# A change to a kernel

A Trainium2 kernel in raw Bass. Each change is traced through the code before it is run; then its result is given, and at the end why.

## The inputs

From the reference program:

~~~python
kernel_name = 'mk_flamingo_gated_d2_seqx_r4_7be636'
~~~

The reference program's inputs, by name, type and shape:

~~~text
x: float32 [16, 112, 256]
ctx_1024: float32 [16, 375, 256]
mask_BxS2_ik0: int32 [16, 375]
g_xattn: float32 [2]
g_ffn: float32 [2]
L0_xattn_ln_t_g: float32 [256]
L0_xattn_ln_t_b: float32 [256]
L0_xattn_ln_a_g: float32 [256]
L0_xattn_ln_a_b: float32 [256]
L0_xattn_Wq: float32 [256, 256]
L0_xattn_bq: float32 [256]
L0_xattn_Wk: float32 [256, 256]
L0_xattn_bk: float32 [256]
L0_xattn_Wv: float32 [256, 256]
L0_xattn_bv: float32 [256]
L0_xattn_ln_p_g: float32 [256]
L0_xattn_ln_p_b: float32 [256]
L0_ffn_router_DE: float32 [256, 8]
L0_ffn_w1_eDF: float32 [8, 256, 704]
L0_ffn_w3_eDF: float32 [8, 256, 704]
L0_ffn_w2_eFD: float32 [8, 704, 256]
L0_ffn_ws1_DF: float32 [256, 704]
L0_ffn_ws3_DF: float32 [256, 704]
L0_ffn_ws2_FD: float32 [704, 256]
L1_xattn_w1_w: float32 [256, 256]
L1_xattn_w1_b: float32 [256]
L1_xattn_w2_w: float32 [256, 512]
L1_xattn_w2_b: float32 [256]
L1_ffn_Wr: float32 [256, 8]
L1_ffn_rb: float32 [8]
L1_ffn_W1: float32 [8, 256, 512]
L1_ffn_W2: float32 [8, 512, 256]
L1_ffn_W3: float32 [8, 256, 512]
L1_ffn_Ws1: float32 [256, 512]
L1_ffn_Ws2: float32 [512, 256]
L1_ffn_Ws3: float32 [256, 512]
~~~

## The kernel

This version passes the check below. Parts that the changes do not touch are left out, as marked.

~~~python
from contextlib import ExitStack
import concourse.bass as bass
from concourse import mybir
F32 = mybir.dt.float32
I32 = mybir.dt.int32
B16 = mybir.dt.bfloat16
ACT = mybir.ActivationFunctionType
ALU = mybir.AluOpType
AX_X = mybir.AxisListType.X
P = 128
NB, T, S, D = 16, 112, 375, 256
KD = D // P
SJ = 3
SR = S // SJ
SPLIT = 112
KV1 = 8
YR = 4
FR = 8
LOADS = ({3: 0, 6: 1, 9: 2, 12: 3}, {0: 0, 2: 1, 5: 2, 7: 3, 9: 4, 11: 5, 13: 6, 15: 7})
DRAIN = NB - 1
ROOT = ((0.703952253, 0.703952253 * 2.38924456), (0.5 * (1.0 + 3.2e-7), 1.5 * (1.0 + 3.2e-7)))
E = 8
SCALE = D ** -0.5
EPS = 1e-5
BIG = 3.0e38
GT = 4
GN = GT * T
FIRST, LAST = -4, NB + 5
VECTORS, SMALL = 6, 11
class Layer:
    def __init__(self, n, F, K, parts, by_dve):
        self.n, self.F, self.K = n, F, K
        self.FC = -(-F // P)
        self.parts, self.width = parts, P // parts
        self.tiles = -(-(NB * T * K // self.width + E - 1) // parts)
        self.steps = NB * T // self.width
        self.by_dve, self.by_act = range(1, by_dve + 1), range(by_dve + 1, parts)
        self.halves = -(-F // 512)
        self.FH = F // self.halves
        self.early = NB // GT - 1
        self.row = D + 1 - n
        self.loop_hi = 4 + (self.tiles - 4) // 4 * 4
    def half(self, c):
        return self.rows(c) <= P // 2
    def rows(self, c):
        return min(P, self.F - c * P)
LAYERS = (Layer(0, 704, 1, 1, 0), Layer(1, 512, 2, 4, 2))
class Arena:
    def __init__(self, *parts):
        self.parts = [[t, a, b] for t, a, b in parts]
    def take(self, *shape):
        n = 1
        for s in shape:
# ... lines 54 to 67 left out
class Count:
    def __init__(self, sem, start=0):
        self.sem, self.start = sem, start
    def at(self, value):
        return value + self.start if self.start else value
class Steps:
    def __init__(self, count):
        self.sem, self.n, self.base = count.sem if count else None, 0, 0
    def one(self):
        self.n += 1
        return 1
    def total(self):
        return self.n if isinstance(self.base, int) else self.base + self.n
def kv_slot(l, b):
    return b % 4 if l.n == 0 else (2, 3, 4, 0, 1, 5, 6, 7)[b % KV1]
def read_order(l):
    return (1, 2, 0, 3) if l.n == 0 else (1, 0, 2, 3)
def ups(l, g, c):
    return g * (l.FC - l.half(l.FC - 1)) + c + 1
def due(value):
    return not isinstance(value, int) or value > 0
def upto(value, most):
    return min(value, most) if isinstance(value, int) else value
def has(b, n=NB):
    return not isinstance(b, int) or 0 <= b < n
def tile_of(t, b):
    return t[0:T, bass.ds(b, 1), :].rearrange("p a d -> p (a d)")
def flamingo(nc, x, ctx, mask, g_xattn, g_ffn, ln_t_g, ln_t_b, ln_a_g, ln_a_b, Wq, bq, Wk, bk, Wv, bv, ln_p_g,
# ... lines 96 to 101 left out
    with stack:
        def sb(name, cols, dt=F32):
            return stack.enter_context(nc.sbuf_tensor(name, [P, cols], dt))
        def sem(name):
            return stack.enter_context(nc.semaphore(name))
        yg = [nc.dram_tensor(f"returned{l.n}", [NB * T * l.K + l.tiles * P, D], F32, kind="Internal").ap()
              for l in LAYERS]
        mask_rows = nc.dram_tensor("mask_rows", [NB, S], F32, kind="Internal").ap()
        xn_rows = [nc.dram_tensor(f"xn_rows{l.n}", [NB, T, l.row], F32, kind="Internal").ap() for l in LAYERS]
        WCOLS = LAYERS[0].F * 4 * E + LAYERS[0].FC * D * E
        W = sb("expert_weights", WCOLS)
        xs_t = sb("x_stream", NB * D)
        xnT_t = sb("xn_turned", KD * NB * T)
        R = sb("work", 7936)
        KT = sb("layer_constants", 1792)
        fixed = sb("fixed", 800)
        ints = sb("ints", 184, I32)
        ps = stack.enter_context(nc.psum_tensor("ps", [P, 8, 512], F32))
        xs = xs_t[:, :].rearrange("p (b d) -> p b d", b=NB)
        xnT = xnT_t[:, :].rearrange("p (k n) -> p k n", k=KD)
        def expert_views(l):
            n13 = E * 4 * l.F
            gu = W[:, 0:n13].rearrange("p (e m k f) -> p e m k f", e=E, m=2, k=KD)
            back = W[:, n13:n13 + E * l.FC * D].rearrange("p (e c d) -> p e c d", e=E, c=l.FC)
            return gu, back
# ... lines 127 to 133 left out
        before = f.take(T // 2).bitcast(B16)
# ... lines 135 to 150 left out
        token_w = f.take(NB, 2)
        tile_expert = ints[:, 0:120]
        slot_token, slot_dest = ints[:, 120:152], ints[:, 152:184]
        kept = {}
        def both_layers(name, l, total):
            if name not in kept:
                kept[name] = sem(name)
            return Count(kept[name], total * l.n)
        def one_layer(kind, name, l):
            return Count(sem(f"{kind}{l.n}_{name}"))
# ... lines 161 to 164 left out
        A, B = [], []
        for l in LAYERS:
# ... lines 167 to 280 left out
            m.ntile, m.cum, m.cum2 = sar.take(E), sar.take(E), sar.take(E)
            m.posf = sar.take(NB * l.K)
            m.tlf, m.pmf = sar.take(NB * l.K), sar.take(NB * l.K)
            m.found, m.parts = sar.take(l.tiles), sar.take(2 * l.tiles)
            m.slotf, m.second = sar.take(l.tiles), sar.take(l.tiles)
            m.tile_no, m.texp = sar.take(l.tiles * l.parts), sar.take(l.tiles * l.parts)
            m.padf, m.padz = sar.take(l.tiles), sar.take(l.tiles)
            m.pad_i = sar.take(l.tiles).bitcast(I32)
            m.colf = sar.take(P // 2).bitcast(B16)
            m.bank_no = sar.take(NB * l.K // 2).bitcast(B16)
            m.token_no = sar.take(1)
            m.tcmp = sar.take(l.tiles * l.parts, E)
            m.rev_i, m.thr_i, m.tile_i, m.bank_i, m.token_i = (sar.take(n).bitcast(I32)
                                                               for n in (E, l.steps, l.tiles * l.parts, NB * l.K, 1))
            m.col_i = m.tcmp.rearrange("p a b -> p (a b)")[:, 0:P].bitcast(I32)
            if l.n == 0:
                m.g = [R[:, 2688:2688 + l.row], *(KT[:, 448 + u * l.row:448 + (u + 1) * l.row] for u in range(3))]
# ... lines 298 to 322 left out
            m.late_done = one_layer("f", "late_done", l)
            m.weights_in = one_layer("f", "weights_in", l)
            m.shared_in = one_layer("f", "shared_in", l)
            m.back_in = one_layer("f", "back_in", l)
# ... lines 327 to 330 left out
            m.disp_pe = both_layers("f_disp_pe", l, 1)
            m.disp_ready = both_layers("f_disp_ready", l, 1)
            m.lk_ready = both_layers("f_lk_ready", l, 1)
            m.gate_ready = both_layers("f_gate_ready", l, 1)
            m.own_dve = one_layer("f", "own_dve", l)
            m.tab_ready = both_layers("f_tab_ready", l, 1)
            m.tab_done = both_layers("f_tab_done", l, 1)
# ... lines 338 to 400 left out
        DMAS = [3 + (l.F % P > 0) for l in LAYERS]
        def attention_left(eng, l):
            a = A[l.n]
            eng.wait_ge(a.final_read.sem, a.final_read.at(NB))
            eng.wait_ge(a.logits_ready.sem, a.logits_ready.at(NB))
            eng.wait_ge(a.xnT_ready.sem, a.xnT_ready.at(NB))
            if l.n == 0:
                eng.wait_ge(a.x_done.sem, a.x_done.at(NB))
            eng.wait_ge(a.xb_ready.sem, a.xb_ready.at(NB))
            for s in (a.rows_out0, a.rows_out1):
                eng.wait_ge(s.sem, s.at(16 * NB // 2))
        def loop(body):
            for i in range(FIRST, LAST):
                body(i, i % 4)
        def run_tiles(eng, l, body, first):
            for i in range(first, l.tiles + 1):
                body(i, i % 4)
# ... lines 418 to 436 left out
        def store(eng, j):
            eng.dma_start(out[j:j + 1].rearrange("a t d -> t (a d)"), tile_of(xs, j)).then_inc(B[1].out_done.sem, 16)
        block = stack.enter_context(nc.Block())
        @block.sync
        def _(sp):
            a = a0 = A[0]
            def x_load(lo, hi):
                sp.dma_start(xs[0:T, lo:hi], x[lo:hi].rearrange("b t d -> t b d")).then_inc(x_in[hi.bit_length() - 2], 16)
            def ctx_load(l, b):
                if not has(b):
# ... lines 447 to 460 left out
            def mask_load(l, b):
                if not has(b):
                    return
                a = A[l.n]
                if due(b - 1):
                    sp.wait_ge(a.max_ready.sem, a.max_ready.at(b - 1))
                row = mask_rows[bass.ds(b, 1), :].rearrange("a s -> (a s)")
                mask_in = (a.mask_in0, a.mask_in1)
                sp.dma_start(a.mask_add[0:T, b % 2], row.partition_broadcast(T)).then_inc(mask_in[b % 2].sem, 16)
            def y_load(b):
                if not has(b):
                    return
                a = A[1]
                if due(b + 1 - YR):
                    sp.wait_ge(a.x2_done.sem, a.x2_done.at(b + 1 - YR))
                sp.dma_start(a.y[0:T, b % YR], yg[0][bass.ds(b * T, T), :]).then_inc(a.y_in[b % YR].sem, 16)
# ... lines 477 to 512 left out
            def experts(l):
                a, m = A[l.n], B[l.n]
                load_shared(sp, l)
                if l.n == 0:
                    for e in range(4, E - 1):
                        load_expert(sp, l, 4 * e, m.weights_in)
                if l.n == 0:
                    sp.wait_ge(m.slots_ready.sem, m.slots_ready.at(1))
# ... lines 521 to 535 left out
            def fin_load(j):
                if j >= NB:
                    return
                if j >= FR:
                    sp.wait_ge(m.fin_ready.sem, m.fin_ready.at(j - FR + 1))
                src = yg[1][0:2 * NB * T, :].rearrange("(k n) d -> n k d", k=2)[j * T:(j + 1) * T]
                sp.dma_start(m.fin[0:T, j % FR], src).then_inc(m.fin_in[j % FR].sem, 16)
# ... lines 543 to 553 left out
        def _(act):
            a0 = A[0]
            for r, v in enumerate((ln_t_b, ln_a_b, bq, bk, ln_t_g, ln_a_g)):
                act.dma_start(a0.vrow[r:r + 1], v.unsqueeze(0)).then_inc(vectors_in, 16)
            def setup(l):
                a = A[l.n]
# ... lines 560 to 587 left out
            def attention(l):
                a = A[l.n]
                def body(i, u):
                    e = LOADS[l.n].get(i, E)
                    if e < E:
                        load_expert(act, l, 4 * e, B[l.n].weights_in)
                    b = i + 2
                    if has(b):
# ... lines 596 to 690 left out
            def gates(l):
                m = B[l.n]
                act.wait_ge(m.lk_ready.sem, m.lk_ready.at(1))
                nc.scalar.activation(token_w[0:T].rearrange("p b k -> p k b")[:, 0:l.K], m.lw[0:T, 0:l.K], ACT.Sigmoid
                                     ).then_inc(m.gate_ready.sem, 1)
                if l.n == 0:
                    act.wait_ge(m.gate_ready.sem, m.gate_ready.at(1))
                    act.dma_start(xn_rows[0][:, :, D:D + 1].rearrange("b t a -> t b a"), token_w[0:T, :, 0:1],
                                  allow_slow_non_contiguous=True).then_inc(m.gates_stored.sem, 16)
            def shared(l, late=False):
                a, m = A[l.n], B[l.n]
                def group(g):
                    for c in range(l.FC):
                        n = g * l.FC + c
                        r = l.rows(c)
                        act.wait_ge(m.gate_done.sem, m.gate_done.at(n + 1))
                        if due(n - 1):
                            act.wait_ge(m.mid_ready.sem, m.mid_ready.at(n - 1))
                        nc.scalar.activation(m.silu_s[c % 2][0:r], ps[0:r, c % 2, 0:GN], ACT.Silu
                                             ).then_inc(m.silu_ready.sem, 1)
                        if g == 1:
                            if l.half(c):
                                up = ps[r:2 * r, c % 2, 0:GN]
                            else:
                                act.wait_ge(m.up_done.sem, m.up_done.at(ups(l, g, c)))
                                up = ps[0:r, 2 + c % 2, 0:GN]
                            nc.scalar.copy(m.midT_s[0:r, c], up).then_inc(m.up_copied.sem, 1)
                        if g == 1 and c == 0:
                            gates(l)
                        if (g, c) == (2, 2) and l.by_act:
                            act.wait_ge(m.slots_ready.sem, m.slots_ready.at(1))
                            copy_half(l, 0, 0)
                            copy_half(l, 0, 1)
                if late:
                    act.wait_ge(m.shared_done.sem, m.shared_done.at(l.early))
                    group(NB // GT - 1)
                    return
                act.wait_ge(a.cross_done.sem, a.cross_done.at(NB))
                act.wait_ge(a.final_done.sem, a.final_done.at(NB))
                for g in range(1, l.early):
                    group(g)
            def copy_half(l, i, half):
                m = B[l.n]
                if not l.by_act or i >= l.tiles:
                    return
                done = (m.rgate_done, m.rup_done)[half]
                copied = (m.gate_copied_a, m.up_copied_a)[half]
                if i:
                    act.wait_ge(done.sem, done.at(i))
                for c in l.by_act:
                    e = act.value_load(tile_expert[0:1, bass.ds(i * l.parts + c, 1)], min_val=0, max_val=E - 1)
                    nc.scalar.copy(m.copy_gu[c - 1][:, half].rearrange("p k f -> p (k f)"),
                                   wgu[l.n][:, bass.ds(e, 1), half].rearrange("p a k f -> p (a k f)")
                                   ).then_inc(copied.sem, 1)
            def copy_back(l, i):
                m = B[l.n]
                if not l.by_act or i >= l.tiles:
                    return
                if i:
                    act.wait_ge(m.rout_done.sem, m.rout_done.at(i))
                for c in l.by_act:
                    e = act.value_load(tile_expert[0:1, bass.ds(i * l.parts + c, 1)], min_val=0, max_val=E - 1)
                    nc.scalar.copy(m.copy_back[c - 1].rearrange("p c d -> p (c d)"),
                                   wback[l.n][:, bass.ds(e, 1)].rearrange("p a c d -> p (a c d)")
                                   ).then_inc(m.back_copied_a.sem, 1)
# ... lines 756 to 761 left out
                def turn(i, u):
                    if has(i, l.tiles):
                        act.wait_ge(m.gturn_done.sem, m.gturn_done.at(i + 1))
                        nc.scalar.copy(m.gT[:, u % 2], ps[:, 2 if i < 2 else 4, 0:KD * P].rearrange("p (k t) -> p k t", k=KD)
                                       ).then_inc(m.gT_ready.sem, 1)
# ... lines 767 to 808 left out
        def _(pe):
# ... lines 810 to 1003 left out
            def both(l, g, c, bank):
                m = B[l.n]
                r = l.rows(c)
                for k in range(KD):
                    ins = mm(ps[0:2 * r, bank, 0:GN], m.ws_mix[:, k], xnT[:, k, g * GN:(g + 1) * GN],
                             start=(k == 0), stop=(k == KD - 1))
                ins.then_inc(m.gate_done.sem, 1)
            def ranks(l):
                m = B[l.n]
                pe.wait_ge(m.disp_sel.sem, m.disp_sel.at(1))
                sel = m.both[0:T].rearrange("p b e -> p (b e)")
                mm(ps[0:T, 1, 0:NB * E], before[0:T], sel, start=True, stop=True)
                mm(ps[0:T, 3, 0:NB * E], ones_b[0:T], sel, start=True, stop=True).then_inc(m.disp_pe.sem, 1)
            def table(l):
                m = B[l.n]
                pe.wait_ge(m.mid_ready.sem, m.mid_ready.at(2 * l.FC + 1))
                pe.wait_ge(m.tab_ready.sem, m.tab_ready.at(1))
                for j in range(NB * l.K):
                    ins = mm(ps[:, 2, 0:2 * l.tiles], m.ohc[0:T, j], m.tab[0:T, j], start=(j == 0),
                             stop=(j == NB * l.K - 1))
                ins.then_inc(m.tab_done.sem, 1)
            def back(l, g, c):
                a, m = A[l.n], B[l.n]
                if c == 0 and g == 0:
                    pe.wait_ge(a.crossT_ready.sem, a.crossT_ready.at(NB))
                    pe.wait_ge(a.final_read.sem, a.final_read.at(NB))
                    pe.wait_ge(m.back_in.sem, m.back_in.at(16 * (DMAS[l.n] - 2)))
                if c == 0 and g:
                    pe.wait_ge(m.shared_read.sem, m.shared_read.at(GT * g))
# ... lines 1033 to 1085 left out
            def routed_read(l):
                m = B[l.n]
                pe.wait_ge(m.rsilu_ready.sem, m.rsilu_ready.at(l.tiles * l.halves))
                pe.wait_ge(m.rmid_ready.sem, m.rmid_ready.at(l.tiles * l.halves))
# ... lines 1090 to 1110 left out
            def routed(l):
# ... lines 1112 to 1115 left out
                def turn(i, u):
                    if has(i, l.tiles):
                        u = u % 4
                        pe.wait_ge(g_in[u].sem, g_in[u].at(16 * (i // 4 + 1)
                                                      if isinstance(i, int) else 4 * (i - u) + 16))
                        if due(i):
                            pe.wait_ge(m.gT_ready.sem, m.gT_ready.at(i))
                        bank = 2 if i < 2 else 4
                        for k in range(KD):
                            ins = nc.tensor.transpose(ps[:, bank, k * P:(k + 1) * P], m.g[u][:, k * P:(k + 1) * P], ident)
                        ins.then_inc(m.gturn_done.sem, 1)
                def half_copied(i, half):
                    nd, na = len(l.by_dve), len(l.by_act)
                    by_d, by_a = ((m.gate_copied_d, m.gate_copied_a), (m.up_copied_d, m.up_copied_a))[half]
                    pe.wait_ge(by_d.sem, by_d.at((i + 1) * nd))
                    if na:
                        pe.wait_ge(by_a.sem, by_a.at((i + 1) * na))
                def body(i, u):
# ... lines 1134 to 1169 left out
                    if has(i - 1, l.tiles):
# ... lines 1171 to 1185 left out
                        for c in range(l.FC):
                            for q in range(l.parts):
# ... lines 1188 to 1190 left out
                                else:
                                    w = wback[l.n][:, bass.ds(e, 1), c, :].rearrange("p a d -> p (a d)")
                                ins = mm(ps[lo:hi, 7, 0:D], m.midT[:, c, lo:hi], w, start=(c == 0), stop=(c == l.FC - 1))
                        ins.then_inc(m.rout_done.sem, 1)
                    if has(i, l.tiles):
# ... lines 1196 to 1213 left out
                back(l, g, l.FC - 2)
                pe.wait_ge(m.weights_in.sem, m.weights_in.at(16 * DMAS[l.n] * (E - 1 + l.n)))
                if l.n == 0:
                    pe.wait_ge(m.late_in.sem, m.late_in.at(16 * DMAS[0]))
                run_tiles(pe, l, body, 0)
            setup(LAYERS[0])
# ... lines 1220 to 1225 left out
        def _(dve):
# ... lines 1227 to 1231 left out
            def masks(a):
                dve.wait_ge(a.mask_all.sem, a.mask_all.at(16))
                v_.tensor_scalar(a.mask_f[0:NB].rearrange("b (j p) -> b j p", j=SJ),
                                 a.mask_i[0:NB].rearrange("b (p j) -> b j p", j=SJ),
                                 0.0, -BIG, ALU.is_equal, ALU.mult).then_inc(a.mask_sum.sem, 1)
            def weights_before(a):
                dve.wait_ge(vectors_ready, 1)
                dve.wait_ge(ident_ready, 5)
                dve.wait_ge(a.setup_pe.sem, a.setup_pe.at(2))
                v_.tensor_tensor(bq_c, bq_c, ps[:, 4, 0:2], ALU.add).then_inc(bias_own, 1)
                v_.tensor_tensor(bk_c, bk_c, ps[:, 4, 2:4], ALU.add).then_inc(bias_own, 1)
                dve.wait_ge(bias_own, 2)
                v_.tensor_tensor(bqbk, bq_c, bk_c, ALU.mult)
                for k in range(KD):
                    ins = v_.tensor_scalar(a.bvec[:, k], ones, ba_c[:, k:k + 1], None, ALU.mult)
                ins.then_inc(a.setup_dve.sem, 1)
            def weights_after(a):
                dve.wait_ge(small_in, 16 * SMALL)
                dve.wait_ge(tanh_ready, 1)
                v_.tensor_scalar(a.gp, a.gp, tanh_g[:, 0:1], None, ALU.mult)
                v_.tensor_scalar(a.bp, a.bp, tanh_g[:, 0:1], None, ALU.mult).then_inc(a.setup_dve.sem, 1)
                dve.wait_ge(wv_in, 16)
                dve.wait_ge(a.setup_pe.sem, a.setup_pe.at(5))
                v_.tensor_tensor(a.vbias[0:T], a.vbias[0:T], ps[0:T, 5, 0:D], ALU.add)
                for k in range(KD):
                    ins = v_.tensor_scalar(a.Wv[:, k], a.Wv[:, k], ga_c[:, k:k + 1], None, ALU.mult)
                ins.then_inc(a.setup_dve.sem, 1)
                dve.wait_ge(a.setup_dve.sem, a.setup_dve.at(3))
            def attention(l):
                a = A[l.n]
                own, chain = Steps(a.dve_own), Steps(a.dve_chain)
                tanh_a = tanh_g[0:T, l.n:l.n + 1]
                lo = 4
                def body(i, u):
# ... lines 1266 to 1274 left out
                    def newton(n):
                        if not roots or l.n == 0:
                            return
                        dve.wait_ge(chain.sem, chain.total())
                        if n % 3 == 0:
                            v_.scalar_tensor_tensor(newt, guess, -ROOT[n // 3][0], guess, ALU.mult, ALU.mult
                                                    ).then_inc(chain.sem, chain.one())
                        elif n % 3 == 1:
                            v_.tensor_tensor(newt, newt, uvar, ALU.mult).then_inc(chain.sem, chain.one())
                        else:
                            v_.scalar_tensor_tensor(rstd[:, w1, :] if n == 5 else guess, newt, ROOT[n // 3][1], guess,
                                                    ALU.add, ALU.mult).then_inc(chain.sem, chain.one())
                    newton(0)
                    b, v = i, u
                    if has(b):
                        dve.wait_ge(a.scores_done.sem, a.scores_done.at(b + 1))
                        if l.n == 1:
                            v_.tensor_reduce(smax[0:T], ps[0:T, 4, 0:S], AX_X, ALU.max).then_inc(own.sem, own.one())
                        else:
                            mask_in = (a.mask_in0, a.mask_in1)[v % 2]
# ... lines 1295 to 1307 left out
                    if has(b):
                        dve.wait_ge(own.sem, own.total())
                        v_.tensor_scalar(nbias[0:T, v:v + 1], smax[0:T], -SCALE, None, ALU.mult
                                         ).then_inc(a.max_ready.sem, 1)
                    b, v = i + 4, u
# ... lines 1313 to 1391 left out
                    if l.n == 0:
                        v_.tensor_scalar(uvar[:, 0:5], mv[:, w, 0:5, 1], EPS, None, ALU.add
                                         ).then_inc(own.sem, own.one())
                        v_.tensor_scalar(uvar[:, 5:6], mv[:, w, 5:6, 1], 1.0 + EPS, EPS * EPS, ALU.mult,
                                         ALU.add).then_inc(own.sem, own.one())
                    else:
                        v_.tensor_scalar(uvar, mv[:, w, :, 1], EPS, None, ALU.add).then_inc(own.sem, own.one())
                    dve.wait_ge(own.sem, own.total())
                    ins = v_.tensor_scalar(guess.bitcast(I32), uvar.bitcast(I32), -0.5, float(0x5f1ffff9), ALU.mult, ALU.add)
                    if l.n == 0:
                        ins.then_inc(a.guess_ready.sem, 1)
                    else:
                        ins.then_inc(chain.sem, chain.one())
                def late_shared(i):
                    for c in ((0, 1), (2,), (3, 4, 5))[i - FIRST] if i - FIRST < 3 else ():
                        middle(LAYERS[0], NB // GT - 1, c)
                    if i == FIRST + 2:
                        results(LAYERS[0], NB // GT - 1)
                def final(b, v):
# ... lines 1411 to 1417 left out
                    else:
                        v_.tensor_scalar(rinv[0:T, v:v + 1], rinv[0:T, v:v + 1], tanh_a, None, ALU.mult
                                         ).then_inc(own.sem, own.one())
                        dve.wait_ge(own.sem, own.total())
# ... lines 1422 to 1424 left out
                def tail(i, u):
                    b = i + 2
                    if l.n == 1 and has(b):
                        dve.wait_ge(a.xpart_done.sem, a.xpart_done.at(b + 1))
                        dve.wait_ge(a.xb_ready.sem, a.xb_ready.at(b + 1))
                        v_.scalar_tensor_tensor(tile_of(xs, b), ps[0:T, 7, D:2 * D], tanh_a, tile_of(xs, b), ALU.mult,
                                                ALU.add).then_inc(a.xpart_read.sem, 1)
                loop(body)
            def results(l, g):
                m = B[l.n]
                tanh_f = tanh_g[0:T, 2 + l.n:3 + l.n]
                if g < l.early:
                    dve.wait_ge(m.shared_done.sem, m.shared_done.at(g + 1))
                for j in (read_order(l) if g == l.early - 1 else range(GT)):
                    xt = tile_of(xs, g * GT + j)
                    if g >= l.early:
                        dve.wait_ge(m.late_done.sem, m.late_done.at(j + 1))
                    v_.scalar_tensor_tensor(xt, ps[0:T, 4 + j, 0:D], tanh_f, xt, ALU.mult, ALU.add
                                            ).then_inc(m.shared_read.sem, 1)
            def middle(l, g, c):
                m = B[l.n]
                n = g * l.FC + c
                r = l.rows(c)
                dve.wait_ge(m.silu_ready.sem, m.silu_ready.at(n + 1))
                if (g, c) == (2, 0):
                    dve.wait_ge(m.shared_done.sem, m.shared_done.at(2))
                if not l.half(c):
                    dve.wait_ge(m.up_done.sem, m.up_done.at(ups(l, g, c)))
                up = ps[r:2 * r, c % 2, 0:GN] if l.half(c) else ps[0:r, 2 + c % 2, 0:GN]
                v_.tensor_tensor(m.midT_s[0:r, c], m.silu_s[c % 2][0:r], up, ALU.mult
                                 ).then_inc(m.mid_ready.sem, 1)
            def dispatch(l):
                a, m = A[l.n], B[l.n]
                own = Steps(m.own_dve)
                attention_left(dve, l)
                def be(v):
                    return v[0:T].rearrange("p b e -> p (b e)")
                def over_e(v):
                    return v.unsqueeze(2).to_broadcast([T, NB, E])
                def over_b(v):
                    return v.unsqueeze(1).to_broadcast([T, NB, E])
                (v_.tensor_tensor(m.sel[0:T], logits[0:T], over_b(rb_bc[0:T]), ALU.add) if l.n else
                v_.tensor_copy(m.sel[0:T], logits[0:T])).then_inc(own.sem, own.one())
                dve.wait_ge(own.sem, own.total())
                for k in range(l.K):
                    oh = (m.oh0, m.oh1)[k]
                    v_.tensor_reduce(m.mx[0:T], m.sel[0:T], AX_X, ALU.max).then_inc(own.sem, own.one())
                    dve.wait_ge(own.sem, own.total())
                    v_.tensor_tensor(m.eq[0:T], m.sel[0:T], over_e(m.mx[0:T]), ALU.is_equal
# ... lines 1474 to 1479 left out
                    dve.wait_ge(own.sem, own.total())
                    v_.tensor_reduce(m.mx[0:T], m.eq[0:T], AX_X, ALU.max).then_inc(own.sem, own.one())
                    dve.wait_ge(own.sem, own.total())
                    v_.tensor_tensor(oh[0:T], m.eq[0:T], over_e(m.mx[0:T]), ALU.is_equal).then_inc(own.sem, own.one())
# ... lines 1484 to 1488 left out
                    dve.wait_ge(own.sem, own.total())
                    v_.tensor_reduce(m.lk[0:T, k], m.acc[0:T], AX_X, ALU.add).then_inc(own.sem, own.one())
                    dve.wait_ge(own.sem, own.total())
                if l.K == 1:
# ... lines 1493 to 1498 left out
                v_.tensor_copy(m.thr[0:T], m.thr_i[0:T]).then_inc(own.sem, own.one())
                v_.tensor_copy(m.tile_no[0:T], m.tile_i[0:T]).then_inc(own.sem, own.one())
                v_.tensor_copy(m.bank_no[0:T], m.bank_i[0:T]).then_inc(own.sem, own.one())
                v_.tensor_copy(m.token_no[0:T], m.token_i[0:T]).then_inc(own.sem, own.one())
# ... lines 1503 to 1522 left out
                results(l, 0)
                count = src[0:T, NB - 1].unsqueeze(2).to_broadcast([T, E, l.steps])
                v_.tensor_tensor(m.cmp[0:T], count, m.thr[0:T].unsqueeze(1).to_broadcast([T, E, l.steps]),
                                 ALU.is_gt).then_inc(own.sem, own.one())
                dve.wait_ge(own.sem, own.total())
                v_.tensor_reduce(m.ntile[0:T], m.cmp[0:T], AX_X, ALU.add).then_inc(own.sem, own.one())
                dve.wait_ge(own.sem, own.total())
                v_.tensor_copy(m.cum[0:T], m.ntile[0:T]).then_inc(own.sem, own.one())
                dve.wait_ge(own.sem, own.total())
                c1, c2 = m.cum, m.cum2
                d = 1
                while d < E:
                    v_.tensor_copy(c2[0:T, 0:d], c1[0:T, 0:d]).then_inc(own.sem, own.one())
                    v_.tensor_tensor(c2[0:T, d:E], c1[0:T, d:E], c1[0:T, 0:E - d], ALU.add).then_inc(own.sem, own.one())
                    dve.wait_ge(own.sem, own.total())
                    c1, c2 = c2, c1
                    d *= 2
                v_.tensor_tensor(c2[0:T], c1[0:T], m.ntile[0:T], ALU.subtract).then_inc(own.sem, own.one())
                dve.wait_ge(own.sem, own.total())
                v_.tensor_scalar(c2[0:T], c2[0:T], float(l.width), None, ALU.mult).then_inc(own.sem, own.one())
                dve.wait_ge(own.sem, own.total())
                v_.tensor_tensor(dst[0:T], src[0:T], tot, ALU.subtract).then_inc(own.sem, own.one())
                dve.wait_ge(own.sem, own.total())
                v_.tensor_tensor(src[0:T], dst[0:T], m.rank[0:T], ALU.add).then_inc(own.sem, own.one())
                dve.wait_ge(own.sem, own.total())
                v_.tensor_tensor(dst[0:T], src[0:T], over_b(c2[0:T]), ALU.add).then_inc(own.sem, own.one())
                dve.wait_ge(own.sem, own.total())
                for k in range(l.K):
                    oh = (m.oh0, m.oh1)[k]
                    v_.tensor_tensor(m.eq[0:T], oh[0:T], dst[0:T], ALU.mult).then_inc(own.sem, own.one())
                    dve.wait_ge(own.sem, own.total())
                    v_.tensor_reduce(m.posf[0:T].rearrange("p (b k) -> p b k", k=l.K)[:, :, k], m.eq[0:T], AX_X, ALU.add
                                     ).then_inc(own.sem, own.one())
                    dve.wait_ge(own.sem, own.total())
                nt = l.tiles * l.parts
                v_.tensor_tensor(m.tcmp[0:T], m.tile_no[0:T].unsqueeze(2).to_broadcast([T, nt, E]),
                                 c1[0:T].unsqueeze(1).to_broadcast([T, nt, E]), ALU.is_ge).then_inc(own.sem, own.one())
                dve.wait_ge(own.sem, own.total())
                v_.tensor_reduce(m.texp[0:T], m.tcmp[0:T], AX_X, ALU.add).then_inc(own.sem, own.one())
                dve.wait_ge(own.sem, own.total())
                v_.tensor_scalar(tile_expert[0:T, 0:nt], m.texp[0:T], float(E - 1), None, ALU.min
                                 ).then_inc(m.disp_ready.sem, 1)
                n = NB * l.K
                def per_slot(v, w):
                    return v.unsqueeze(2).to_broadcast([T, n, w])
                def per_row(v, w):
                    return v.unsqueeze(1).to_broadcast([T, n, w])
                v_.tensor_scalar(m.padz[0:T], m.tile_no[0:T, 0:l.tiles], 1.0, float(P), ALU.add, ALU.mult).then_inc(own.sem, own.one())
                dve.wait_ge(own.sem, own.total())
                hi, lo = m.tab[0:T, :, 0:l.tiles], m.tab[0:T, :, l.tiles:2 * l.tiles]
                v_.tensor_tensor(hi, per_slot(m.posf[0:T], l.tiles), per_row(m.padz[0:T], l.tiles), ALU.is_ge
                                 ).then_inc(own.sem, own.one())
                dve.wait_ge(own.sem, own.total())
                v_.tensor_reduce(m.tlf[0:T], hi, AX_X, ALU.add).then_inc(own.sem, own.one())
                dve.wait_ge(own.sem, own.total())
                v_.scalar_tensor_tensor(m.pmf[0:T], m.tlf[0:T], -float(P), m.posf[0:T], ALU.mult, ALU.add
                                        ).then_inc(own.sem, own.one())
                v_.tensor_tensor(lo, per_slot(m.tlf[0:T], l.tiles), per_row(m.tile_no[0:T, 0:l.tiles], l.tiles), ALU.is_equal
                                 ).then_inc(own.sem, own.one())
                dve.wait_ge(own.sem, own.total())
                v_.tensor_tensor(hi, lo, per_slot(m.bank_no[0:T], l.tiles), ALU.mult).then_inc(own.sem, own.one())
                dve.wait_ge(own.sem, own.total())
                v_.tensor_scalar(lo, lo, m.token_no[0:T], None, ALU.mult).then_inc(own.sem, own.one())
                for j in range(n):
                    v_.tensor_scalar(m.ohc[0:T, j], m.colf[0:T], m.pmf[0:T, j:j + 1], None, ALU.is_equal
                                     ).then_inc(own.sem, own.one())
                dve.wait_ge(own.sem, own.total())
                dve.nop(nofuse=True).then_inc(m.tab_ready.sem, 1)
                m.dve_steps = own.n
            def found(l):
                m = B[l.n]
                dve.wait_ge(m.tab_done.sem, m.tab_done.at(1))
                v_.tensor_copy(m.parts, ps[:, 2, 0:2 * l.tiles]).then_inc(m.tab_read.sem, 1)
                dve.wait_ge(m.tab_read.sem, m.tab_read.at(1))
                dve.nop(nofuse=True)
                v_.scalar_tensor_tensor(m.found, m.parts[:, 0:l.tiles], float(T), m.parts[:, l.tiles:2 * l.tiles], ALU.mult,
                                        ALU.add).then_inc(m.tab_read.sem, 1)
            def slots(l):
                m = B[l.n]
                own = Steps(m.own_dve)
                own.n = m.dve_steps
                dve.wait_ge(m.tab_read.sem, m.tab_read.at(2))
                dve.nop(nofuse=True)
                found = m.found
                v_.scalar_tensor_tensor(m.padz, found, 0.0, m.padf, ALU.is_equal, ALU.mult).then_inc(own.sem, own.one())
                if l.n == 0:
                    v_.tensor_scalar(slot_token[:, 0:l.tiles], found, -1.0, 0.0, ALU.add, ALU.max
                                     ).then_inc(own.sem, own.one())
                else:
                    v_.tensor_scalar(m.slotf, found, -1.0, 0.0, ALU.add, ALU.max).then_inc(own.sem, own.one())
                dve.wait_ge(own.sem, own.total())
                if l.n == 1:
                    v_.tensor_scalar(m.second, m.slotf, float(NB * T), -float(NB * T), ALU.is_ge, ALU.mult
                                     ).then_inc(own.sem, own.one())
                    dve.wait_ge(own.sem, own.total())
                    v_.tensor_tensor(slot_token[:, 0:l.tiles], m.slotf, m.second, ALU.add).then_inc(own.sem, own.one())
                v_.scalar_tensor_tensor(slot_dest[:, 0:l.tiles], found, -1.0, m.padz, ALU.add, ALU.add
                                        ).then_inc(m.dest_done.sem, 1)
                dve.wait_ge(own.sem, own.total())
                dve.wait_ge(m.dest_done.sem, m.dest_done.at(1))
                dve.nop(nofuse=True).then_inc(m.slots_ready.sem, 1)
            def shared(l):
                for g in range(2, l.early):
                    for c in range(l.FC):
                        middle(l, g, c)
                        if c == 0:
                            results(l, g - 1)
                        if (g, c) == (2, 1):
                            found(l)
                            slots(l)
                            copy_half(l, 0, 0)
                            copy_half(l, 0, 1)
            def copy_half(l, i, half):
                m = B[l.n]
                if not l.by_dve or i >= l.tiles:
                    return
                done = (m.rgate_done, m.rup_done)[half]
                copied = (m.gate_copied_d, m.up_copied_d)[half]
                if i:
                    dve.wait_ge(done.sem, done.at(i))
                for c in l.by_dve:
                    e = dve.value_load(tile_expert[0:1, bass.ds(i * l.parts + c, 1)], min_val=0, max_val=E - 1)
                    v_.tensor_copy(m.copy_gu[c - 1][:, half].rearrange("p k f -> p (k f)"),
                                   wgu[l.n][:, bass.ds(e, 1), half].rearrange("p a k f -> p (a k f)")
                                   ).then_inc(copied.sem, 1)
            def copy_back(l, i):
                m = B[l.n]
                if not l.by_dve or i >= l.tiles:
                    return
                if i:
                    dve.wait_ge(m.rout_done.sem, m.rout_done.at(i))
                for c in l.by_dve:
                    e = dve.value_load(tile_expert[0:1, bass.ds(i * l.parts + c, 1)], min_val=0, max_val=E - 1)
                    v_.tensor_copy(m.copy_back[c - 1].rearrange("p c d -> p (c d)"),
                                   wback[l.n][:, bass.ds(e, 1)].rearrange("p a c d -> p (a c d)")
                                   ).then_inc(m.back_copied_d.sem, 1)
            def routed(l):
                m = B[l.n]
                copy_back(l, 0)
                def out(i, u):
                    if has(i, l.tiles):
                        u = u % 4
                        dve.wait_ge(m.rout_done.sem, m.rout_done.at(i + 1))
                        if not isinstance(i, int) or i >= 2:
                            yscat = (m.yscat0, m.yscat1, m.yscat2, m.yscat3)[(u - 2) % 4]
                            j = i - 2
                            dve.wait_ge(yscat.sem, yscat.at(16 * (j // 4 + 1)
                                                          if isinstance(j, int) else 4 * (j - (u - 2) % 4) + 16))
                        v_.tensor_copy(m.yo[:, u % 2], ps[:, 7, 0:D]).then_inc(m.y_ready.sem, 1)
# ... lines 1672 to 1709 left out
            l, m = LAYERS[1], B[1]
            own = Steps(Count(dve_last))
            dve.wait_ge(m.gate_ready.sem, m.gate_ready.at(1))
            v_.tensor_scalar(token_w[0:T], token_w[0:T], tanh_g[0:T, 3:4], None, ALU.mult).then_inc(own.sem, own.one())
            dve.wait_ge(own.sem, own.total())
            for j in range(0, NB, 2):
# ... lines 1716 to 1730 left out
        def _(pool):
# ... lines 1732 to 1754 left out
            def attention(l):
                a = A[l.n]
                def roots(i):
                    own = Steps(a.root_own)
                    own.n = 7 * (i - FIRST - 1)
                    pool.wait_ge(a.guess_ready.sem, a.guess_ready.at(i - FIRST))
# ... lines 1761 to 1790 left out
            def middle(l, g, c, copied):
                m = B[l.n]
                r = l.rows(c)
                pool.wait_ge(m.silu_ready.sem, m.silu_ready.at(g * l.FC + c + 1))
                pool.wait_ge(m.up_copied.sem, m.up_copied.at(copied + c + 1))
                g_.tensor_tensor(m.midT_s[0:r, c], m.silu_s[c % 2][0:r], m.midT_s[0:r, c], ALU.mult
                                 ).then_inc(m.mid_ready.sem, 1)
# ... lines 1798 to 1816 left out
            def routed(l):
# ... lines 1818 to 1821 left out
                def gather(i):
# ... lines 1823 to 1826 left out
                    if i >= 4:
# ... lines 1828 to 1830 left out
                        pool.nop(nofuse=True)
                    g_.indirect_dma_start(out=m.g[i % 4], out_offset=None, in_=rows,
                                          in_offset=bass.IndirectOffsetOnAxis(ap=slot_token[:, i:i + 1], axis=0)
                                          ).then_inc(g_in[i % 4].sem, 16)
                for i in range(4):
                    gather(i)
                for i in range(l.tiles):
# ... lines 1838 to 1840 left out
                    g_.indirect_dma_start(out=yg[l.n][:, :],
                                          out_offset=bass.IndirectOffsetOnAxis(ap=slot_dest[:, i:i + 1], axis=0),
                                          in_=m.yo[:, i % 2], in_offset=None).then_inc(yscat[i % 4].sem, 16)
            for l in LAYERS:
                if l.n == 1:
                    a = A[1]
                    pool.dma_start(a.b2, w2_b.partition_broadcast(P)).then_inc(a.b2_in.sem, 16)
                    pool.wait_ge(a.b2_in.sem, a.b2_in.at(16))
                    g_.tensor_scalar(a.b2, a.b2, tanh_g[:, 1:2], None, ALU.mult).then_inc(a.setup_dve.sem, 1)
                    pool.wait_ge(a.setup_dve.sem, a.setup_dve.at(1))
                attention(l)
                dispatch(l)
                routed(l)
_INS = ['x', 'ctx_1024', 'mask_BxS2_ik0', 'g_xattn', 'g_ffn', 'L0_xattn_ln_t_g', 'L0_xattn_ln_t_b',
# ... lines 1855 to 1859 left out
_OUTS = [((NB, T, D), 'float32')]
def kernel(**inputs):
# ... lines 1862 to 1867 left out
    for name in _INS:
        a = _np.ascontiguousarray(inputs[name])
        arrays[f"in_{name}_dram"] = a
        args.append(nc.dram_tensor(f"in_{name}_dram", a.shape, _mybir.dt.from_np(a.dtype), kind="ExternalInput").ap())
    for i, (shape, dtype) in enumerate(_OUTS):
        dt = _mybir.dt.from_np(_np.dtype(dtype))
        args.append(nc.dram_tensor(f"out_{i}_dram", shape, dt, kind="ExternalOutput").ap())
# ... lines 1875 to 1879 left out
~~~

## The check

Each version is built for the chip and then run in the instruction-level simulator with its race detector on. The run must end, and the outputs must be finite and agree with the reference within bounds. A version can fail by a data race, a semaphore race, a deadlock, NaN or inf, wrong values, a read of memory that it has not written, or a refusal by the build. The simulator fills memory that was never written with NaN and refuses most reads of bytes that still belong to an earlier tile. The race detector takes semaphore waits and drains, with what follows from them, as order. Queue order serves between TensorE's matmuls and transposes, except in the row-tile case below; on another engine it does not order a compute instruction's write after an earlier compute instruction's read, whatever the distance. It also counts as data races, when nothing orders them, two engines on one PSUM bank and 32-partition quadrant, reads included; two matmuls from different row tiles of one tiling mode into one bank and quadrant; and two Pool instructions in which different Q7 cores both read or both write the same 16 partitions, the cores being counted from each operand's start partition. A wait on an engine's compute instruction covers its earlier compute instructions. Most reads of SBUF or PSUM bytes last written under another tensor's name are refused, padding included.

## Change 1, to the kernel above

~~~diff
--- before.py
+++ after.py
@@ -23,6 +23,7 @@
 SCALE = D ** -0.5
 EPS = 1e-5
 BIG = 3.0e38
+WHOLE = 2.0 ** 23
 GT = 4
 GN = GT * T
 FIRST, LAST = -4, NB + 5
@@ -719,6 +720,7 @@
                             gates(l)
                         if (g, c) == (2, 2) and l.by_act:
                             act.wait_ge(m.slots_ready.sem, m.slots_ready.at(1))
+                            act.wait_ge(m.weights_in.sem, m.weights_in.at(16 * DMAS[l.n] * E))
                             copy_half(l, 0, 0)
                             copy_half(l, 0, 1)
                 if late:
@@ -1554,27 +1556,18 @@
                     v_.tensor_reduce(m.posf[0:T].rearrange("p (b k) -> p b k", k=l.K)[:, :, k], m.eq[0:T], AX_X, ALU.add
                                      ).then_inc(own.sem, own.one())
                     dve.wait_ge(own.sem, own.total())
-                nt = l.tiles * l.parts
-                v_.tensor_tensor(m.tcmp[0:T], m.tile_no[0:T].unsqueeze(2).to_broadcast([T, nt, E]),
-                                 c1[0:T].unsqueeze(1).to_broadcast([T, nt, E]), ALU.is_ge).then_inc(own.sem, own.one())
-                dve.wait_ge(own.sem, own.total())
-                v_.tensor_reduce(m.texp[0:T], m.tcmp[0:T], AX_X, ALU.add).then_inc(own.sem, own.one())
-                dve.wait_ge(own.sem, own.total())
-                v_.tensor_scalar(tile_expert[0:T, 0:nt], m.texp[0:T], float(E - 1), None, ALU.min
-                                 ).then_inc(m.disp_ready.sem, 1)
                 n = NB * l.K
                 def per_slot(v, w):
                     return v.unsqueeze(2).to_broadcast([T, n, w])
                 def per_row(v, w):
                     return v.unsqueeze(1).to_broadcast([T, n, w])
-                v_.tensor_scalar(m.padz[0:T], m.tile_no[0:T, 0:l.tiles], 1.0, float(P), ALU.add, ALU.mult).then_inc(own.sem, own.one())
+                v_.tensor_scalar(m.tlf[0:T], m.posf[0:T], 1.0 / P, 0.5 / P - 0.5, ALU.mult, ALU.add).then_inc(own.sem, own.one())
+                dve.wait_ge(own.sem, own.total())
+                v_.tensor_scalar(m.tlf[0:T], m.tlf[0:T], WHOLE, None, ALU.add).then_inc(own.sem, own.one())
+                dve.wait_ge(own.sem, own.total())
+                v_.tensor_scalar(m.tlf[0:T], m.tlf[0:T], -WHOLE, None, ALU.add).then_inc(own.sem, own.one())
                 dve.wait_ge(own.sem, own.total())
                 hi, lo = m.tab[0:T, :, 0:l.tiles], m.tab[0:T, :, l.tiles:2 * l.tiles]
-                v_.tensor_tensor(hi, per_slot(m.posf[0:T], l.tiles), per_row(m.padz[0:T], l.tiles), ALU.is_ge
-                                 ).then_inc(own.sem, own.one())
-                dve.wait_ge(own.sem, own.total())
-                v_.tensor_reduce(m.tlf[0:T], hi, AX_X, ALU.add).then_inc(own.sem, own.one())
-                dve.wait_ge(own.sem, own.total())
                 v_.scalar_tensor_tensor(m.pmf[0:T], m.tlf[0:T], -float(P), m.posf[0:T], ALU.mult, ALU.add
                                         ).then_inc(own.sem, own.one())
                 v_.tensor_tensor(lo, per_slot(m.tlf[0:T], l.tiles), per_row(m.tile_no[0:T, 0:l.tiles], l.tiles), ALU.is_equal
@@ -1588,6 +1581,19 @@
                                      ).then_inc(own.sem, own.one())
                 dve.wait_ge(own.sem, own.total())
                 dve.nop(nofuse=True).then_inc(m.tab_ready.sem, 1)
+                m.dve_steps, m.last_tile = own.n, c1
+            def tile_experts(l):
+                m = B[l.n]
+                own = Steps(m.own_dve)
+                own.n = m.dve_steps
+                nt = l.tiles * l.parts
+                v_.tensor_tensor(m.tcmp[0:T], m.tile_no[0:T].unsqueeze(2).to_broadcast([T, nt, E]),
+                                 m.last_tile[0:T].unsqueeze(1).to_broadcast([T, nt, E]), ALU.is_ge).then_inc(own.sem, own.one())
+                dve.wait_ge(own.sem, own.total())
+                v_.tensor_reduce(m.texp[0:T], m.tcmp[0:T], AX_X, ALU.add).then_inc(own.sem, own.one())
+                dve.wait_ge(own.sem, own.total())
+                v_.tensor_scalar(tile_expert[0:T, 0:nt], m.texp[0:T], float(E - 1), None, ALU.min
+                                 ).then_inc(m.disp_ready.sem, 1)
                 m.dve_steps = own.n
             def found(l):
                 m = B[l.n]
@@ -1628,8 +1634,11 @@
                         if c == 0:
                             results(l, g - 1)
                         if (g, c) == (2, 1):
+                            tile_experts(l)
                             found(l)
                             slots(l)
+                            if l.n == 1:
+                                dve.wait_ge(B[1].weights_in.sem, B[1].weights_in.at(16 * DMAS[l.n] * E))
                             copy_half(l, 0, 0)
                             copy_half(l, 0, 1)
             def copy_half(l, i, half):
~~~

### Trace

1. Hunks in order.
 - A constant `WHOLE = 2.0 ** 23` is added.
 - ACT `shared`: a wait on `m.weights_in` for `16 * DMAS[l.n] * E` goes before `copy_half(l, 0, 0)`.
 - DVE `dispatch`: the tile-expert block (`m.tcmp`, `m.texp`, `tile_expert`, `disp_ready`) leaves. The `m.padz` and `hi`/`ALU.is_ge` count of `m.tlf` is replaced by three scalar instructions on `m.tlf`, stepping `own_dve`.
 - DVE: a new `tile_experts(l)` holds the moved block and reads `m.last_tile`.
 - DVE `shared`: `tile_experts(l)` runs before `found(l)`, and layer 1 gains a `weights_in` wait.

2. The ACT wait. `copy_half` runs only `if ... l.by_act`. Layer 0 has `parts` 1, so `range(1, 1)` is empty and the wait is skipped. In layer 1, F = 512 gives `DMAS[1] = 3`, so the target is 16*3*8 = 384. Can it be reached? `LOADS[1]` names eight experts, 0 to 7, issued by ACT in attention, before `shared`. PE waits on `16 * DMAS[l.n] * (E - 1 + l.n)`, which is also 384. The target agrees. The interior of `load_expert` is left out.

3. The DVE wait has the same target. The loads are issued by ACT's attention body, ahead of the ACT work that feeds `silu_ready`. No printed line makes those loads wait for DVE's later step, so no cycle is visible here.

4. The moved block and its semaphore numbers. `dispatch` ends with `m.dve_steps, m.last_tile = own.n, c1`. `tile_experts` starts at that number, adds two steps, waits after each and saves `own.n` again. `slots` continues from it. The numbering is continuous. `disp_ready` still goes up once per layer.

5. Which of the two scan buffers is `c1`? E = 8 gives d = 1, 2, 4, that is, three swaps, so `c1` is `m.cum2` and `c2` is `m.cum`. The base computation then writes only `c2`. `m.last_tile` names the inclusive count, as the old block did. Whether another buffer overlays these arena pieces before (2, 1) cannot be settled, as the arena lines are partly left out.

6. Readers of `tile_expert`. ACT's copies wait on `slots_ready`. DVE raises it after waits on `own` and `dest_done`, whose instructions follow the `tile_expert` write, and a wait on an instruction covers its earlier ones. DVE's own `value_load` comes after those waits too. PE's read of `tile_expert` is in left-out lines. The later write is harmless where PE reaches that read after the shared matmuls, and nothing printed shows otherwise.

7. `m.padz` is no longer written in `dispatch`. Its remaining use in `slots` writes it first, with `ALU.is_equal, ALU.mult`, then waits on `own` before `slot_dest` reads it. The removal closes there.

8. Order in the new chain. Each of the three `m.tlf` instructions increments `own`, and a `dve.wait_ge(own.sem, own.total())` follows each. All operands are fp32 in SBUF with immediate scalars. `m.posf` was waited for after its last reduce. There is no race and no illegal operand.

9. Numeric question: does the trick give floor(pos/128)? The old code counted tiles with pos >= (t+1)*128, so positions start from 0. The first instruction gives x = (pos + 0.5)/128 - 0.5. For pos = 128, x = 0.50390625. Adding 2^23 = 8388608 gives a sum in the range where fp32 steps by 1, so it rounds to 8388609 and the subtraction gives 1. For pos = 255, x = 1.496, which gives 1. A middle trip, pos = 1000: x = 7.316, which gives 7, and 1000 // 128 = 7. All of these are right.

10. First tile: pos = 0 gives x = -0.49609375. The sum 8388607.504 lies below 2^23, where a 24-bit significand steps by 0.5, not 1. The neighbours are 8388607.5 and 8388608, and the nearer is 8388607.5. The result is stored as fp32, and the next instruction adds -2^23, giving `m.tlf` = -0.5. The limit is x = -0.25, reached at pos = 31.5. Pos = 31 has x = -0.25390625, which gives -0.5. Pos = 32 has x = -0.24609375, which gives 0. So positions 0 to 31 get -0.5 where the old code gave 0.

11. Does a later line absorb -0.5? `m.pmf = -128*tlf + posf` becomes pos + 64, a wrong column. `lo` is `is_equal` of `m.tlf` against `m.tile_no`, whole numbers from 0, so every entry is 0. `hi = lo * bank_no` is 0, and `lo * token_no` is 0. The token adds nothing to the table matmul. No line rounds or clamps `m.tlf`.

12. Are those positions occupied? The base of the first expert with tokens is (inclusive - own) * width = 0, and its ranks start at 0, so at least one token sits there with any input. Layer 0 has 16*112 = 1792 tokens over 8 experts, so up to 32 tokens are lost, and 32 whenever that expert has 32 or more. In layer 1, width 32, the whole first step is lost.

13. What follows in layer 0? In `found`, the sum for slots 0 to 31 of tile 0 is 0*T + 0 = 0. In `slots`, `found == 0` makes `m.padz = padf`, and the destination is a pad row. `slot_token` is max(-1, 0) = 0, so the gather stays valid and repeats token 0. The scatter `out=yg[l.n][:, :]` then never names the rows of the lost tokens.

14. Who else writes those rows? `yg` is an Internal DRAM tensor, and the only printed write to it is that scatter. For layer 1, `y_load` reads `yg[0][bass.ds(b * T, T), :]` for every b, including the missing rows. They hold the simulator's NaN fill. The exact consumer of `a.y` is in left-out lines, but it has to carry the routed result into the token stream and the output. In layer 1, `fin_load` likewise reads all 2*NB*T rows of `yg[1]`, missing rows included.

15. Correction of emphasis on step 13: the loss is not merely a zero contribution. A skipped row is an unwritten row, so the effect is NaN and not a small finite error. If the DRAM read itself were refused as unwritten, the name of the failure would be G. The check says such memory is filled with NaN, which points to a value travelling on.

16. Weighing. The rounding fault holds on every schedule and every input, since position 0 is always used. Both new waits have reachable totals, and the moved block keeps its order as far as printed. The forecast is a failure by NaN, first coming from unwritten `yg[0]` rows. A refused read is the next candidate, and finite wrong values would follow only if unwritten DRAM were benign.

Verdict before the run: it produces NaN or inf (chance of passing: 4 in 100).

### Result

The version produced NaN or inf.

~~~text
NonfiniteError: returned0 has 6656 nan elements, 23.214285714285715%
~~~

## Trying a fix

Step 10 found the rounding fault; step 14 found the unwritten rows. In `returned0`, 6656 elements are 26 rows of D = 256, and 23.214285714285715% of 28672 = T * D, one `y_load`. `WHOLE` must keep every sum where fp32 steps by 1, including negative x.

~~~diff
--- before.py
+++ after.py
@@ -24,5 +24,5 @@
 EPS = 1e-5
 BIG = 3.0e38
-WHOLE = 2.0 ** 23
+WHOLE = 1.5 * 2.0 ** 23
 GT = 4
 GN = GT * T
~~~

With 12582912 every sum stays between 2^23 and 2^24. Position 0 gives x = -0.49609375 and rounds to 0; position 127 gives 0.49609375 and also 0; 128 gives 1. No position ties, and all immediates are exact in fp32. No count or space changes. The remaining risk is layer 1: its new `weights_in` waits, or an arena overlay of `m.cum2` or `m.tcmp` in left-out lines. A pass is likely. Chance of passing: 86 in 100.

The patched version passed the check.

The run confirms that the patched version passes on the check's inputs; it was not run on a chip. The patch cures the fault: `m.tlf` is now a whole number from position 0 on, and the moved block and both waits stay. It adds no order and gives up nothing. No other printed place uses `WHOLE`. The try's reading of the percentage as "one `y_load`" is likely, since the message names only the tensor.

## Why change 1 failed

The rule is fp32 arithmetic applied to the code: adding and subtracting a constant rounds to a whole number only where the sum lies in the range with a spacing of 1. The Trainium skill's page "VectorE: DVE Perf Modes" gives FP32 internal compute. Before the change, `m.tlf` was a sum of `ALU.is_ge` results, so it was whole and never negative. A chip would be harmed too: layer 1 would use whatever stale bytes those rows held (not run).

The trace in hindsight. The forecast was right, and by the true cause. Step 10 decided it, with the spacing below 2^23, and steps 11 to 14 carried it to the unwritten rows. The result settles step 15's doubt: the missing rows were reported as NaN, not as a refused read, and their number stays within step 12's bound of 32. The patched version keeps the moved block and both waits, and its pass shows no second fault behind the first, in line with steps 2 to 8. Steps 2, 5, 6 and 14 leaned partly on left-out lines: the inside of `load_expert`, the arena overlays, PE's read of `tile_expert`, and the consumer of `a.y`.

To carry over. When a comparison count is replaced by adding and subtracting a large fp32 constant, compute the smallest input by hand: if the offset input can be negative, a constant of 2^23 drops into the range where fp32 still holds halves.
